# A change to a kernel

A Trainium2 kernel in raw Bass. Each change is traced through the code before it is run; then its result is given, and at the end why.

## The inputs

From the reference program:

~~~python
kernel_name = 'mk_perceiver_d1_seqx_r8_52d259'
~~~

The reference program's inputs, by name, type and shape:

~~~text
x: float32 [16, 32, 128]
ctx_1024: float32 [16, 512, 128]
mask_BxS2_bf1: bool [16, 512]
L0_xattn_ln1_s: float32 [128]
L0_xattn_ln1_b: float32 [128]
L0_xattn_lnc_s: float32 [128]
L0_xattn_lnc_b: float32 [128]
L0_xattn_Wq: float32 [128, 1024]
L0_xattn_Wkv: float32 [128, 2048]
L0_xattn_null_kv: float32 [2, 64]
L0_xattn_Wo: float32 [1024, 128]
L0_xattn_lno_s: float32 [128]
L0_xattn_lno_b: float32 [128]
L0_attn_w_qkv: float32 [128, 384]
L0_attn_b_qkv: float32 [384]
L0_attn_w_out: float32 [128, 128]
L0_attn_b_out: float32 [128]
L0_ffn_gate_w: float32 [128, 8]
L0_ffn_dense_1_w: float32 [8, 512, 128]
L0_ffn_dense_1_b: float32 [8, 512]
L0_ffn_dense_2_w: float32 [8, 128, 256]
L0_ffn_dense_2_b: float32 [8, 128]
~~~

## The kernel

This version passes the check below. Parts that the changes do not touch are left out, as marked.

~~~python
from contextlib import ExitStack
import concourse.bass as bass
from concourse import mybir
ALU = mybir.AluOpType
ACT = mybir.ActivationFunctionType
AX = mybir.AxisListType
F32 = mybir.dt.float32
I32 = mybir.dt.int32
BF16 = mybir.dt.bfloat16
U8 = mybir.dt.uint8
P = 128
B, N, C = 16, 32, 128
M = 512
H, D = 16, 64
GB = P // N
G = B // GB
T = M // P
HG = H // GB
KC = H * D // P
LD = C // 16
LR = 32 // LD
LJ = N + 1
PADS = 64 - N
E = 8
EB = 4
PASS = ((range(0, G - 1), slice(0, (G - 1) * P)), (range(G - 1, G), slice((G - 1) * P, G * P)))
BODY_STEPS = 54
POOL_STEPS = 33
SCALE = H ** -0.5
BIG = 3e38
MAGIC = 0x5F3759DF
V_LN1S, V_LN1B, V_LNCS, V_LNCB, V_BQ, V_BK, V_BV, V_NK, V_NV = range(9)
V_B1 = 9
V_N = V_B1 + E * 4
K_ID, K_R, K_V, K_IOTA = 0, P, P + LR, 2 * P + LR
K_COLS = K_IOTA + E
def at(t, i):
    return t[i] if isinstance(i, int) else t[bass.ds(i, 1)].squeeze(0)
def col(t, i):
    return t[:, i] if isinstance(i, int) else t[:, bass.ds(i, 1)].squeeze(1)
class Chain:
    def __init__(self, eng, sem):
        self.eng, self.sem, self.n, self.base = eng, sem, 0, 0
    def link(self, ins):
        ins.then_inc(self.sem, 1)
        self.n += 1
        self.eng.wait_ge(self.sem, self.base + self.n)
    def loop(self, it, per_body):
        self.start = self.n
        self.base = it * per_body
        self.per_body = per_body
    def end(self, times):
        assert self.n - self.start == self.per_body, (self.n - self.start, self.per_body)
        self.n += (times - 1) * self.per_body
        self.base = 0
def inv_sqrt(eng, link, tmp, out, var, eps, n, stt):
    v, a = (t[:, 0:n] for t in tmp)
    link(eng.tensor_scalar(v, var, eps, None, ALU.add))
    link(eng.tensor_scalar(out.bitcast(I32), v.bitcast(I32), -0.5, float(MAGIC), ALU.mult, ALU.add))
    for _ in range(3):
        link(eng.tensor_tensor(a, out, out, ALU.mult))
        if stt:
            link(eng.scalar_tensor_tensor(a, a, -0.5, v, ALU.mult, ALU.mult))
            link(eng.scalar_tensor_tensor(out, a, 1.5, out, ALU.add, ALU.mult))
        else:
            link(eng.tensor_tensor(a, a, v, ALU.mult))
            link(eng.tensor_scalar(a, a, -0.5, 1.5, ALU.mult, ALU.add))
            link(eng.tensor_tensor(out, out, a, ALU.mult))
def perceiver(nc, x, ctx_in, mask, vec, rows, const, wqT, wkT, wvT, wv, wo, wqkv, wout, gate, w1, w2, b2, out):
    with ExitStack() as ctx:
        def sb(name, shape, dt=F32):
            return ctx.enter_context(nc.sbuf_tensor(name, shape, dt))
        def ps(name, shape=(P, 512)):
            return ctx.enter_context(nc.psum_tensor(name, list(shape), F32))
        def sem(name):
            return ctx.enter_context(nc.semaphore(name))
        X = sb("X", [P, G, C])
        VEC = sb("VEC", [P, V_N])
        ROWS = sb("ROWS", [P, 3, C])
        CON = sb("CON", [P, K_COLS])
# ... lines 81 to 89 left out
        CTX = sb("CTX", [P, B, T, C])
        MK8 = sb("MK8", [P, B, M], U8)
        MB = sb("MB", [P, 2, M], BF16)
        A = sb("A", [P, H, C])
        Bm = sb("Bm", [P, H, C])
        U = sb("U", [P, P])
        NVW = sb("NVW", [P, C])
# ... lines 97 to 101 left out
        SNR = sb("SNR", [P, B, N])
        rowtmp = sb("rowtmp", [P, G, C])
        NC = sb("NC", [P, GB, T, C])
        cnT = sb("cnT", [P, 2, M])
        QK = sb("QK", [P, GB, H, N])
        SM = sb("SM", [P, GB, HG, M])
        PT = sb("PT", [P, T, M])
        AC = sb("AC", [P, H, P])
        PNR = sb("PNR", [P, GB, N])
        PNT = sb("PNT", [P, P])
# ... lines 112 to 137 left out
        XR = sb("XR", [P, GB, LR, N])
# ... lines 139 to 143 left out
        SL = sb("SL", [P, 16, LJ])
        PL = sb("PL", [P, 16, N])
        PLT = sb("PLT", [P, 4, P])
# ... lines 147 to 163 left out
        gp2 = sb("gp2", [P, G])
        gwT = sb("gwT", [E, G * P])
        b1g = sb("b1g", [P, E, 2])
        b1v = sb("b1v", [P, E, 2])
        W1s = [sb(f"W1s{i}", [P, 2, 2, P]) for i in range(EB)]
        W2s = [sb(f"W2s{i}", [P, 2, C]) for i in range(EB)]
        for b in range(0, 2 * (E - EB), 2):
            W1s.append(CTX[:, b, :, :].rearrange("p (v i) m -> p v i m", v=2))
            W2s.append(CTX[:, b + 1, 0:2, :])
        hg, hv = [SM[:, 2 * i, 0:2, :] for i in range(2)], [SM[:, 2 * i, 2:4, :] for i in range(2)]
        hs, hT = [SM[:, 2 * i + 1, 0:2, :] for i in range(2)], [SM[:, 2 * i + 1, 2:4, :] for i in range(2)]
        pS = [ps("pS0"), ps("pS1")]
        pP = [ps("pP0"), ps("pP1")]
        pA, pC = ps("pA"), ps("pC")
        pM = [ps("pM0"), ps("pM1")]
        ld_x, ld_vec, ld_con, ld_rows = sem("ld_x"), sem("ld_vec"), sem("ld_con"), sem("ld_rows")
        ld_wq, ld_wk, ld_wvT, ld_wv, ld_wo = sem("ld_wq"), sem("ld_wk"), sem("ld_wvT"), sem("ld_wv"), sem("ld_wo")
        ld_ctx = [sem(f"ld_ctx{g}") for g in range(G)]
        ld_mask = sem("ld_mask")
        ld_loc, ld_wl = sem("ld_loc"), sem("ld_wl")
# ... lines 184 to 201 left out
        qk_ready, qk_copied = sem("qk_ready"), sem("qk_copied")
        scores_ready, shift_ready, exp_done = sem("scores_ready"), sem("shift_ready"), sem("exp_done")
        probs_normed = sem("probs_normed")
        probsT_ready, pt_copied = sem("probsT_ready"), sem("pt_copied")
        pv_ready, ac_copied, pnT_ready = sem("pv_ready"), sem("ac_copied"), sem("pnT_ready")
        out_ready, out_copied = sem("out_ready"), sem("out_copied")
        l_xn, l_xT, l_xTc = sem("l_xn"), sem("l_xT"), sem("l_xTc")
        l_q, l_k, l_v = sem("l_q"), sem("l_k"), sem("l_v")
        l_kc, l_vc = sem("l_kc"), sem("l_vc")
        pad_ready = sem("pad_ready")
        l_s, l_sub, l_exp, l_p, l_pT, l_pTc = (sem("l_s"), sem("l_sub"), sem("l_exp"), sem("l_p"), sem("l_pT"),
                                               sem("l_pTc"))
        l_s1 = sem("l_s1")
        l_o, l_oc, l_y, l_yc = sem("l_o"), sem("l_oc"), sem("l_y"), sem("l_yc")
        f_n, f_T, f_Tc, f_g, f_gc, f_gd, f_ge, f_w, f_wT, f_wTc, f_b, done = (
            sem(f"f_{n}") for n in ("n", "T", "Tc", "g", "gc", "gd", "ge", "w", "wT", "wTc", "b", "done"))
        e_h, e_hc, e_sg, e_hT, e_y, e_yc = (sem(f"e_{n}") for n in ("h", "hc", "sg", "hT", "y", "yc"))
        x1_ready, x2_ready, st_out = sem("x1_ready"), sem("x2_ready"), sem("st_out")
        def passed(eng, i):
            if not isinstance(i, int):
                eng.sem_inc(wait_passed[eng.engine], 1)
        ident = CON[:, K_ID:K_ID + P]
        block = ctx.enter_context(nc.Block())
        @block.sync
        def _(sp):
            sp.dma_start(X[:, :, :], x.rearrange("(g p) c -> p g c", p=P)).then_inc(ld_x, 16)
            sp.dma_start(VEC[:, :], vec).then_inc(ld_vec, 16)
            sp.dma_start(CON[:, :], const).then_inc(ld_con, 16)
            sp.dma_start(WqT[:, :, :], wqT.rearrange("(k p) c -> p k c", p=P)).then_inc(ld_wq, 16)
            sp.dma_start(WkT[:, :, :], wkT.rearrange("(k p) c -> p k c", p=P)).then_inc(ld_wk, 16)
            for g in range(G):
                sp.dma_start(CTX[:, GB * g:GB * (g + 1), :, :],
                             ctx_in[GB * g * M:GB * (g + 1) * M, :].rearrange("(b p t) c -> p b t c", p=P, t=T)
                             ).then_inc(ld_ctx[g], 16)
                if g == 0:
                    sp.dma_start(Wv[:, :], wv).then_inc(ld_wv, 16)
                    sp.dma_start(WvT[:, :, :], wvT.rearrange("(k p) c -> p k c", p=P)).then_inc(ld_wvT, 16)
                    sp.dma_start(Wo[:, :, :], wo.rearrange("(k p) c -> p k c", p=P)).then_inc(ld_wo, 16)
            sp.dma_start(ROWS[:, :, :], rows.broadcast_to([P, 3, C])).then_inc(ld_rows, 16)
            sp.dma_start(Wqkv[:, :], wqkv).then_inc(ld_loc, 16)
            sp.dma_start(Wout[:, :], wout).then_inc(ld_loc, 16)
            sp.dma_start(Gate[:, :], gate).then_inc(ld_loc, 16)
            sp.dma_start(B2[:, :], b2).then_inc(ld_loc, 16)
            for e in range(E):
                if e == EB:
                    sp.wait_ge(ctx_normed, 2 * GB)
                sp.dma_start(W1s[e][:, :, :, :], w1[e]).then_inc(ld_e[e], 16)
                sp.dma_start(W2s[e][:, :, :], w2[e]).then_inc(ld_e[e], 16)
            sp.wait_ge(done, 1)
            sp.dma_start(out.rearrange("(g p) c -> p g c", p=P), X[:, :, :]).then_inc(st_out, 16)
            sp.wait_ge(st_out, 16)
        @block.gpsimd
        def _(pool):
# ... lines 255 to 257 left out
            def mask_bias(b, k):
                pool.tensor_copy(MB[:, k, :], col(MK8, b)).then_inc(mask_copied, 1)
                pool.wait_ge(mask_copied, b + 1)
                passed(pool, b)
                pool.tensor_scalar(MB[:, k, :], MB[:, k, :], BIG, -BIG, ALU.mult, ALU.add).then_inc(mask_ready, 1)
            ch = Chain(pool, pool_step)
            def link(ins):
                ch.link(ins)
                passed(pool, ch.base)
            def ctx_inv(k, pairs):
                c = slice(k * T, (k + 2) * T)
                pool.wait_ge(moments_ready, pairs)
                passed(pool, pairs)
                inv_sqrt(pool, link, (cn_v, cn_a), crs[:, c], cmv[:, c, 1], 1e-6, 2 * T, False)
                link(pool.tensor_tensor(cnm[:, c], cmv[:, c, 0], crs[:, c], ALU.mult))
                pool.tensor_scalar(cnm[:, c], cnm[:, c], -1.0, None, ALU.mult).then_inc(inv_ready, 1)
            def out_norm(g):
                xr = col(X, g)
# ... lines 276 to 279 left out
                link(pool.tensor_tensor(y1[:, :], y1[:, :], ROWS[:, 1, :], ALU.add))
                pool.tensor_tensor(xr, xr, y1[:, :], ALU.add).then_inc(x1_ready, 1)
            pool.wait_ge(ld_mask, 16)
            mask_bias(0, 0)
            mask_bias(1, 1)
            def masks(b):
                for k in range(2):
                    pool.wait_ge(masked, (b + k - 1) * HG)
                    mask_bias(b + k, k)
            def body(it, first=False):
                masks(it * GB + 2)
                ctx_inv(0, it * 2 + 1)
                if not first:
                    out_norm(it - 1)
                masks(it * GB + 4)
                ctx_inv(2, it * 2 + 2)
# ... lines 296 to 305 left out
        def _(act):
            act.dma_start(MK8[:, :, :].rearrange("p b m -> p (b m)"), mask.broadcast_to([P, B * M])).then_inc(ld_mask, 16)
            def copy_cT(b, k, first=False):
# ... lines 309 to 311 left out
                act.activation(cnT[:, k % 2, :], pC[:, :], ACT.Identity, bias=VEC[:, V_LNCB:V_LNCB + 1],
                               scale=VEC[:, V_LNCS:V_LNCS + 1]).then_inc(cT_copied, 1)
            def copy_qk(g, first=False):
                for q in range(HG):
# ... lines 316 to 327 left out
            def copy_pT(b, tiles, first=False):
                for t in tiles:
                    act.wait_ge(probsT_ready, b * T + t + 1)
                    if t == 0 and not first:
                        act.wait_ge(pv_ready, b)
                    act.copy(PT[:, t, :], pP[t % 2][:, :]).then_inc(pt_copied, 1)
            def ctx_apply(g, k):
                if k % 2 == 0:
# ... lines 336 to 340 left out
                ins.then_inc(ctx_normed, 1)
            def copy_ac(b, k, reads=None):
                act.wait_ge(pv_ready, b + 1)
                if reads is not None:
                    act.wait_ge(out_ready, reads)
                act.activation(AC[:, :, N * k:N * k + N], pA[:, :].rearrange("p (h i) -> p h i", h=H), ACT.Identity,
                               bias=VEC[:, V_LNCB:V_LNCB + 1], scale=VEC[:, V_LNCS:V_LNCS + 1]).then_inc(ac_copied, 1)
            def copy_out(g):
                act.wait_ge(out_ready, g + 1)
                act.copy(OUT1[:, :], pC[:, 0:C]).then_inc(out_copied, 1)
            def copy_xgT(g):
                act.wait_ge(l_xT, g + 1)
                act.copy(xgT[:, :], pC[:, 0:P])
                act.copy(XR[:, :, :, :], pC[:, 0:P].rearrange("p (b i) -> p b i", b=GB).unsqueeze(2)
                         .broadcast_to([P, GB, LR, N])).then_inc(l_xTc, 1)
            def local_qk(g):
                act.wait_ge(l_k, g + 1)
                act.activation(qT[:, :], pM[0][:, 0:P], ACT.Identity, bias=qbias[:, :], scale=LD ** -0.5)
                for r in range(LR):
                    ins = act.activation(Kbd[:, :, r, 0:N], pM[0][:, P:2 * P].rearrange("p (b i) -> p b i", b=GB),
                                         ACT.Identity, bias=kbias[:, r:r + 1], scale=CON[:, K_R + r:K_R + r + 1])
                ins.then_inc(l_kc, 1)
            def local_exp(g):
                act.wait_ge(l_sub, g + 1)
                act.activation(SL[:, :, :], SL[:, :, :], ACT.Exp).then_inc(l_exp, 1)
            def copy_plT(g):
                act.wait_ge(l_pT, g + 1)
                act.copy(PLT[:, :, :].rearrange("p a b -> p (a b)"), pM[0][:, :]).then_inc(l_pTc, 1)
# ... lines 369 to 375 left out
            for q in range(H // 4):
                act.wait_ge(wA_ready, q + 1)
                copy_heads(A, (pP, pS), q, wA_copied)
            act.wait_ge(xT_ready, 1)
            act.activation(xnT[:, :], pM[1][:, :], ACT.Identity, bias=VEC[:, V_LN1B:V_LN1B + 1],
                           scale=VEC[:, V_LN1S:V_LN1S + 1]).then_inc(xT_copied, 1)
            act.wait_ge(sn_ready, 1)
            act.copy(sn_pad[:, :], pM[0][:, :]).then_inc(sn_copied, 1)
            copy_qk(0, True)
            copy_cT(0, 0, True)
            for q in range(H // 4):
                act.wait_ge(wB_ready, q + 1)
                copy_heads(Bm, (pP, pM), q, wB_copied)
            exps(0, 0)
            copy_cT(1, 1, True)
# ... lines 391 to 393 left out
            def body(it, first=False, last=False):
                for k in range(GB):
                    b = it * GB + k
                    ahead = HG if k < 2 else HG - 1
                    if not (first and k == 0):
                        copy_ac(b - 1, (k - 1) % GB, it if k == 1 and not first else None)
                    if k == 2 and not first:
                        copy_xgT(it - 1)
                    if not (last and k == GB - 1):
                        exps(b + 1, (k + 1) % GB, range(ahead))
                    if not (first and k == 0 or last and k > 0):
                        ctx_apply(it + (k + 3) // GB, (k + 3) % GB)
                    if k == 0 and not first:
                        copy_out(it - 1)
                    if k == 1 and not last:
                        copy_qk(it + 1)
                    copy_pT(b, (0, 1), first and k == 0)
                    if not (last and k == GB - 1):
                        exps(b + 1, (k + 1) % GB, range(ahead, HG))
                    if k == 2 and not first:
                        local_qk(it - 1)
                    if not (last and k > 0):
                        copy_cT(b + 3, k + 1)
                    copy_pT(b, (2,))
                    if k == 3 and not first:
                        copy_plT(it - 1)
                    copy_pT(b, (3,))
                    if k == 2 and not first:
                        local_exp(it - 1)
            act.wait_ge(pad_ready, 1)
            body(0, first=True)
            with act.Fori(1, G - 1) as it:
                body(it)
            body(G - 1, last=True)
            copy_ac(B - 1, GB - 1)
            copy_out(G - 1)
            def copy_fnT(p):
                act.wait_ge(f_T, p + 1)
                act.copy(fnT[:, PASS[p][1]], (pA, pC)[p][:, 0:len(PASS[p][0]) * P]).then_inc(f_Tc, 1)
            def gelu(n):
                toks = PASS[0][1]
                for i in range(2):
                    act.wait_ge(e_hc, n * 2 + i + 1)
                    act.activation(hs[n % 2][:, i, toks], hg[n % 2][:, i, toks], ACT.Gelu_apprx_sigmoid).then_inc(e_sg, 1)
            def gelu2(n, odd):
                toks = PASS[1][1]
                act.wait_ge(e_hc, n * 2 + 2)
                act.activation(hs[odd][:, :, toks], hg[odd][:, :, toks], ACT.Gelu_apprx_sigmoid).then_inc(e_sg, 2)
            def gate_exp(p):
                act.wait_ge(f_gd, p + 1)
                gs = slice(PASS[p][0][0], PASS[p][0][-1] + 1)
                act.activation(gp2[:, gs], gd[:, gs], ACT.Exp).then_inc(f_ge, 1)
            copy_fnT(0)
            gelu(0)
            copy_xgT(G - 1)
            gate_exp(0)
            gelu(1)
            local_qk(G - 1)
            gelu(2)
            gelu(3)
            local_exp(G - 1)
            gelu(4)
            gelu(5)
            copy_plT(G - 1)
            gelu(6)
            gelu(7)
            copy_fnT(1)
            gate_exp(1)
            gelu2(E, 0)
            gelu2(E + 1, 1)
            act.wait_ge(f_wT, 1)
            act.copy(gwT[:, :], pM[0][0:E, :]).then_inc(f_wTc, 1)
            with act.Fori(1, E // 2) as it:
                for odd in range(2):
                    gelu2(it * 2 + E + odd, odd)
        @block.tensor
        def _(pe):
            def head_products(L, R, banks, q, done):
                for a in range(2):
                    for e in range(2):
                        ins = pe.matmul(banks[q % 2][e][:, a * C:(a + 1) * C], L[64 * e:64 * e + 64, 2 * q + a, :],
                                        R[64 * e:64 * e + 64, 2 * q + a, :], start=True, stop=True)
                ins.then_inc(done, 1)
            pe.wait_ge(ld_wq, 16)
# ... lines 478 to 482 left out
            for q in range(H // 4):
                if q >= 2:
                    pe.wait_ge(wA_copied, q - 1)
                head_products(WqT, WkT, (pP, pS), q, wA_ready)
            pe.wait_ge(x_normed, 1)
            pe.wait_ge(ld_con, 16)
# ... lines 489 to 509 left out
            def scores(b, k, g, quartets=range(HG), first=False):
# ... lines 511 to 514 left out
                for q in quartets:
                    if not (first and q < 2):
                        pe.wait_ge(masked, b * HG + q - 1)
                    pe.matmul(pS[q % 2][:, :], QK[:, k, 4 * q:4 * q + 4, :].rearrange("p h i -> p (h i)"),
                              cnT[:, k % 2, :], start=True, stop=True).then_inc(scores_ready, 1)
            def probs_T(b, k, t, first=False):
# ... lines 521 to 594 left out
            def local_pT(g):
                pe.wait_ge(l_p, g + 1)
                for r in range(4):
                    ins = pe.transpose(pM[0][:, r * P:(r + 1) * P],
                                       PL[:, 4 * r:4 * r + 4, :].rearrange("p h j -> p (h j)"), ident)
                ins.then_inc(l_pT, 1)
            def local_pv(g):
                pe.wait_ge(l_pTc, g + 1)
                passed(pe, g)
                for b in range(GB):
                    for r in range(4):
                        ins = pe.matmul(pM[1][32 * r:32 * r + 32, N * b:N * b + N], Vbd[:, b, 32 * r:32 * r + 32],
                                        PLT[:, r, N * b:N * b + N], start=True, stop=True)
                ins.then_inc(l_o, 1)
            def local_out(g):
                pe.wait_ge(l_oc, g + 1)
                pe.matmul(pM[1][:, P:2 * P], oT[:, :], Wout[:, :], start=True, stop=True).then_inc(l_y, 1)
            def body(it, first=False, last=False):
                for k in range(GB):
                    b = it * GB + k
                    if not (last and k >= GB - 2):
                        scores(b + 2, (k + 2) % GB, it + (k + 2) // GB, range(0, 2))
                    probs_T(b, k, 0, first and k == 0)
                    if not (last and k >= GB - 2):
                        scores(b + 2, (k + 2) % GB, it + (k + 2) // GB, range(2, HG))
                    if k == 0 and not first:
                        project(it - 1, b + 3)
                    if k == 1 and not last:
                        qk(it + 1)
                    if k == 2 and not first:
                        local_qkv(it - 1)
                    probs_T(b, k, 1, first and k == 0)
                    if not (last and k > 0):
                        if k == 0 and not first:
                            pe.wait_ge(out_copied, it)
                        if k == 2 and not first:
                            pe.wait_ge(l_xTc, it)
                        ctx_T(b + 3, (k + 3) % GB)
                    probs_T(b, k, 2)
                    pv(b, k, 0, first and k == 0)
                    if k == 3 and not first:
                        local_pT(it - 1)
                    probs_T(b, k, 3)
                    pv(b, k, 1)
                    if k == 2 and not first:
                        local_scores(it - 1)
                    if k == 3 and not first:
                        local_pv(it - 1)
                    pv(b, k, 2)
                    if k == 3 and not first:
                        local_out(it - 1)
                    pv(b, k, 3)
                    if k == 1 and not first:
                        local_T(it - 1, B if last else b + 4)
# ... lines 649 to 654 left out
            def gate(p):
                groups, toks = PASS[p]
                bank = (pA, pC)[p]
                pe.wait_ge(f_n, p + 1)
                for i, g in enumerate(groups):
                    ins = pe.transpose(bank[:, i * P:(i + 1) * P], fn[:, g, :], ident)
                ins.then_inc(f_T, 1)
                pe.wait_ge(f_Tc, p + 1)
                for i, g in enumerate(groups):
                    ins = pe.matmul(bank[:, 384 + i * E:384 + (i + 1) * E], fnT[:, g * P:(g + 1) * P], Gate[:, :],
                                    start=True, stop=True)
                ins.then_inc(f_g, 1)
            def hidden(n):
                pe.wait_ge(ld_e[n], 32)
                for i in range(2):
                    if n:
                        pe.wait_ge(e_hc, n * 2 + i - 1)
                    for v in range(2):
                        ins = pe.matmul((pS, pP)[i][v][:, PASS[0][1]], W1s[n][:, v, i, :], fnT[:, PASS[0][1]],
                                        start=True, stop=True)
                    ins.then_inc(e_h, 1)
            def hidden2(n):
                pe.wait_ge(e_hc, max(n - 1, E) * 2)
                for i in range(2):
                    for v in range(2):
                        ins = pe.matmul((pS, pP)[n % 2][v][:, i * P:(i + 1) * P], W1s[n - E][:, v, i, :],
                                        fnT[:, PASS[1][1]], start=True, stop=True)
                ins.then_inc(e_h, 2)
            def down(p, n):
                pe.wait_ge(e_hT, n * 2 + 2)
                if n:
                    pe.wait_ge(e_yc, n - p * (n > E))
                if n == 0 or n == E + 1:
                    pe.wait_ge(f_gc, p + 1)
                bank = pC if p and n % 2 else pA
                for g in PASS[p][0]:
                    for i in range(2):
                        ins = pe.matmul(bank[:, g * C:(g + 1) * C], hT[n % 2][:, i, g * P:(g + 1) * P],
                                        W2s[n % E][:, i, :], start=(i == 0), stop=(i == 1))
                ins.then_inc(e_y, 1)
            pe.wait_ge(ac_copied, B)
            gate(0)
# ... lines 697 to 704 left out
            hidden(3)
            down(0, 2)
            local_scores(G - 1)
            hidden(4)
            down(0, 3)
            hidden(5)
            down(0, 4)
            local_pT(G - 1)
            hidden(6)
            down(0, 5)
            local_pv(G - 1)
            hidden(7)
            local_out(G - 1)
            down(0, 6)
            gate(1)
            hidden2(E)
            down(0, E - 1)
            for e in range(1, E):
                hidden2(E + e)
                if e == 3:
                    pe.wait_ge(f_w, 2)
                    for g in range(G):
                        ins = pe.transpose(pM[0][0:E, g * P:(g + 1) * P], gw[:, g, :], ident)
                    ins.then_inc(f_wT, 1)
                if e == 5:
                    pe.wait_ge(f_wTc, 1)
                    for g in range(G):
                        ins = pe.matmul(pM[1][:, g * C:(g + 1) * C], gwT[:, g * P:(g + 1) * P], B2[:, :],
                                        start=True, stop=True)
                    ins.then_inc(f_b, 1)
                down(1, E + e - 1)
            down(1, 2 * E - 1)
        @block.vector
        def _(dve):
# ... lines 739 to 760 left out
            dve.wait_ge(blk_zero, 3)
            place(NKblk, lambda e, kp: VEC[64 * e:64 * e + 64, V_NK:V_NK + 1].broadcast_to([64, 4]), nk_placed)
            dve.wait_ge(ld_x, 16)
            link(norm_rows(lambda g: rowtmp[:, g, :], lambda g: X[:, g, :], 1e-5, G))
            norm_rows(lambda g: rowtmp[:, g, :], lambda g: rowtmp[:, g, :], 1e-6, G).then_inc(x_normed, 1)
            def ctx_stats(g, k):
                passed(dve, g)
                for t in range(T):
                    src = CTX[:, GB * g + k, t, :] if isinstance(g, int) else col(CTX, g * GB + k)[:, t, :]
                    ins = dve.bn_stats(cstat[:, k * T + t, :], src)
                return ins
# ... lines 772 to 795 left out
            def mask_max(b, k):
# ... lines 797 to 807 left out
                dve.scalar_tensor_tensor(snm[:, k, :], null, SCALE, negm[:, k, :], ALU.mult,
                                         ALU.add).then_inc(shift_ready, 1)
            def sums(b, k):
                dve.wait_ge(exp_done, (b + 1) * (HG + 1))
# ... lines 812 to 817 left out
            def local_norm1(g):
                dve.wait_ge(out_copied, g + 1)
                passed(dve, g)
                link(dve.bn_stats(ostat[:, :], OUT1[:, :]))
                passed(dve, g)
                link(dve.bn_aggr(omv[:, :], ostat[:, :]))
                inv_sqrt(dve, link, (nt_v, nt_a), ors[:, :], omv[:, 1:2], 1e-6, 1, True)
                dve.sem_inc(out_inv, 1)
            def local_norm2(g):
                xr = col(X, g)
                dve.wait_ge(x1_ready, g + 1)
                norm_rows(lambda _: xg[:, :], lambda _: xr, 1e-5, 1).then_inc(l_xn, 1)
            def local_v(g):
                dve.wait_ge(l_v, g + 1)
                dve.tensor_tensor(Vbd[:, :, :], pM[1][:, :].rearrange("p (b c) -> p b c", b=GB),
                                  CON[:, K_V:K_V + C].unsqueeze(1).broadcast_to([P, GB, C]), ALU.mult).then_inc(l_vc, 1)
            def local_max(g):
                dve.wait_ge(l_s1, g * 2 + 2)
                views = [pM[i][:, 0:2 * LR * LJ].rearrange("p (h j) -> p h j", j=LJ) for i in range(2)]
                for i in range(2):
                    ins = dve.tensor_reduce(lmax[:, 8 * i:8 * i + 8], views[i], AX.X, ALU.max)
                link(ins)
                for i in range(2):
                    ins = dve.tensor_tensor(SL[:, 8 * i:8 * i + 8, :], views[i],
                                            lmax[:, 8 * i:8 * i + 8].unsqueeze(2).broadcast_to([P, 8, LJ]),
                                            ALU.subtract)
                ins.then_inc(l_sub, 1)
            def local_probs(g):
                dve.wait_ge(l_exp, g + 1)
                link(dve.tensor_scalar(SL[:, :, N:LJ], SL[:, :, N:LJ], float(PADS), None, ALU.mult))
                link(dve.tensor_reduce(lden[:, :], SL[:, :, :], AX.X, ALU.add))
                link(dve.reciprocal(lrec[:, :], lden[:, :]))
                dve.tensor_tensor(PL[:, :, :], SL[:, :, 0:N], lrec[:, :].unsqueeze(2).broadcast_to([P, 16, N]),
                                  ALU.mult).then_inc(l_p, 1)
            def local_o(g):
                dve.wait_ge(l_o, g + 1)
                dve.tensor_scalar(oT[:, :], pM[1][:, 0:P], VEC[:, V_BV:V_BV + 1], None, ALU.add).then_inc(l_oc, 1)
            def local_add(g):
                xr = col(X, g)
                dve.wait_ge(l_y, g + 1)
                link(dve.tensor_tensor(xr, xr, pM[1][:, P:2 * P], ALU.add))
                link(dve.tensor_tensor(xr, xr, ROWS[:, 2, :], ALU.add))
            mask_max(0, 0)
            first_norm(2)
            mask_max(1, 1)
            sums(0, 0)
            for g in range(1, G):
                dve.wait_ge(ld_ctx[g], 16)
            dve.wait_ge(ld_rows, 16)
            dve.tensor_scalar(qbias[:, :], VEC[:, V_BQ:V_BQ + 1], LD ** -0.5, None, ALU.mult)
            link(dve.tensor_scalar(kbias[:, :], CON[:, K_R:K_R + LR], VEC[:, V_BK:V_BK + 1], None, ALU.mult))
            for b in range(GB):
                ins = dve.tensor_copy(Kbd[:, b, :, N], kbias[:, :])
            ins.then_inc(pad_ready, 1)
            def body(it, first=False, last=False):
                for k in range(GB):
                    b = it * GB + k
                    if not (last and k >= GB - 2):
                        mask_max(b + 2, (k + 2) % GB)
                    if k == 2 and not first:
                        local_v(it - 1)
                    if k == 3 and not first:
                        local_probs(it - 1)
                    if k == GB - 1:
                        if not first:
                            dve.wait_ge(out_ready, it)
                        dve.transpose(PNT[:, :], PNR[:, :, :].rearrange("p k g -> p (k g)")).then_inc(pnT_ready, 1)
                        dve.wait_ge(pnT_ready, it + 1)
                    if not last and k == 0:
                        ctx_moments(it + 1, 0).then_inc(moments_ready, 1)
                    if not (last and k == GB - 1):
                        sums(b + 1, (k + 1) % GB)
                    if k == 1 and not first:
                        local_norm2(it - 1)
                    if not last and k == 1:
                        ctx_moments(it + 1, 2).then_inc(moments_ready, 1)
                    if k == 0 and not first:
                        local_norm1(it - 1)
                    if k == 2 and not first:
                        local_max(it - 1)
                    if k == 3 and not first:
                        local_o(it - 1)
                        local_add(it - 1)
# ... lines 901 to 906 left out
            def ffn_norm(groups):
                norm_rows(lambda i: fn[:, groups[i], :], lambda i: X[:, groups[i], :], 1e-5,
                          len(groups)).then_inc(f_n, 1)
            def gate_best(p):
                gs = slice(PASS[p][0][0], PASS[p][0][-1] + 1)
                n = gs.stop - gs.start
                dve.wait_ge(f_g, p + 1)
                ins = dve.tensor_copy(gt[:, gs, :].rearrange("p g e -> p (g e)"), (pA, pC)[p][:, 384:384 + n * E])
                ins.then_inc(f_gc, 1)
                dve.wait_ge(f_gc, p + 1)
                def first_best(src, m, one_hot):
                    link(dve.tensor_reduce(m[:, gs], src[:, gs, :], AX.X, ALU.max))
                    link(dve.tensor_tensor(g_a[:, gs, :], src[:, gs, :], over_experts(m, gs), ALU.is_equal))
                    link(dve.tensor_tensor(g_a[:, gs, :], g_a[:, gs, :],
                                           CON[:, K_IOTA:K_IOTA + E].unsqueeze(1).broadcast_to([P, n, E]), ALU.mult))
                    link(dve.tensor_reduce(gi[:, gs], g_a[:, gs, :], AX.X, ALU.max))
                    link(dve.tensor_tensor(one_hot[:, gs, :], g_a[:, gs, :], over_experts(gi, gs), ALU.is_equal))
                first_best(gt, gm1, g_is1)
                link(dve.scalar_tensor_tensor(g_rest[:, gs, :], g_is1[:, gs, :], -BIG, gt[:, gs, :], ALU.mult, ALU.add))
                first_best(g_rest, gm2, g_is2)
                dve.tensor_tensor(gd[:, gs], gm2[:, gs], gm1[:, gs], ALU.subtract).then_inc(f_gd, 1)
            def over_experts(t, gs):
                return t[:, gs].unsqueeze(2).broadcast_to([P, gs.stop - gs.start, E])
            def gate_weights(p):
                gs = slice(PASS[p][0][0], PASS[p][0][-1] + 1)
                dve.wait_ge(f_ge, p + 1)
                link(dve.tensor_scalar(gp1[:, gs], gp2[:, gs], 1.0, None, ALU.add))
                link(dve.reciprocal(gp1[:, gs], gp1[:, gs]))
                link(dve.tensor_tensor(gp2[:, gs], gp2[:, gs], gp1[:, gs], ALU.mult))
                link(dve.tensor_tensor(g_is1[:, gs, :], g_is1[:, gs, :], over_experts(gp1, gs), ALU.mult))
                link(dve.tensor_tensor(g_is2[:, gs, :], g_is2[:, gs, :], over_experts(gp2, gs), ALU.mult))
                dve.tensor_tensor(gw[:, gs, :], g_is1[:, gs, :], g_is2[:, gs, :], ALU.add).then_inc(f_w, 1)
                dve.wait_ge(f_w, p + 1)
            def clip(n):
                toks = PASS[0][1]
                for i in range(2):
                    dve.wait_ge(e_h, n * 2 + i + 1)
                    if i == 0 and n >= 2:
                        dve.wait_ge(e_hT, n * 2 - 2)
                    dve.tensor_scalar(hg[n % 2][:, i, toks], (pS, pP)[i][0][:, toks], b1g[:, n, i:i + 1], 9.0, ALU.add,
                                      ALU.min)
                    dve.tensor_scalar(hv[n % 2][:, i, toks], (pS, pP)[i][1][:, toks], b1v[:, n, i:i + 1], -8.0,
                                      ALU.add, ALU.max).then_inc(e_hc, 1)
            def clip2(n, e, odd):
                toks = PASS[1][1]
                dve.wait_ge(e_h, n * 2 + 2)
                dve.wait_ge(e_hT, n * 2 - 2)
                for i in range(2):
                    bank = slice(i * P, (i + 1) * P)
                    dve.tensor_scalar(hg[odd][:, i, toks], (pS, pP)[odd][0][:, bank], col(b1g, e)[:, i:i + 1], 9.0,
                                      ALU.add, ALU.min)
                    dve.tensor_scalar(hv[odd][:, i, toks], (pS, pP)[odd][1][:, bank], col(b1v, e)[:, i:i + 1], -8.0,
                                      ALU.add, ALU.max).then_inc(e_hc, 1)
            def swiglu(n):
                toks = PASS[0][1]
                dve.wait_ge(e_hc, n * 2 + 2)
                for i in range(2):
                    dve.wait_ge(e_sg, n * 2 + i + 1)
                    if i == 0 and n >= 2:
                        dve.wait_ge(e_y, n - 1)
                    dve.scalar_tensor_tensor(hT[n % 2][:, i, toks], hv[n % 2][:, i, toks], 10.0, hs[n % 2][:, i, toks],
                                             ALU.min, ALU.mult).then_inc(e_hT, 1)
            def swiglu2(n, odd):
                toks = PASS[1][1]
                dve.wait_ge(e_sg, n * 2 + 2)
                dve.wait_ge(e_y, n - 1)
                dve.scalar_tensor_tensor(hT[odd][:, :, toks], hv[odd][:, :, toks], 10.0, hs[odd][:, :, toks],
                                         ALU.min, ALU.mult).then_inc(e_hT, 2)
            def add_expert(p, n, e, bank=pA):
                dve.wait_ge(e_y, n + 1)
                if not (isinstance(n, int) and n == 0):
                    dve.wait_ge(e_yc, n)
                for g in PASS[p][0]:
                    ins = dve.scalar_tensor_tensor(X[:, g, :], bank[:, g * C:(g + 1) * C],
                                                   col(gw.rearrange("p g e -> p e g"), e)[:, g:g + 1], X[:, g, :],
                                                   ALU.mult, ALU.add)
                ins.then_inc(e_yc, 1)
            def expert_step(e):
                clip(e)
                add_expert(0, e - 1, e - 1)
                swiglu(e)
            ffn_norm(PASS[0][0])
            b1 = VEC[:, V_B1:V_B1 + 4 * E].rearrange("p (e v i) -> p e v i", v=2, i=2)
            dve.tensor_copy(b1g[:, :, :], b1[:, :, 0, :])
            link(dve.tensor_scalar(b1v[:, :, :], b1[:, :, 1, :], 1.0, None, ALU.add))
            local_norm1(G - 1)
            clip(0)
            local_norm2(G - 1)
            swiglu(0)
            gate_best(0)
            clip(1)
            gate_weights(0)
            add_expert(0, 0, 0)
            swiglu(1)
            local_v(G - 1)
            expert_step(2)
            expert_step(3)
            local_max(G - 1)
            expert_step(4)
            local_probs(G - 1)
            expert_step(5)
            expert_step(6)
            local_o(G - 1)
            clip(E - 1)
            local_add(G - 1)
            ffn_norm(PASS[1][0])
            add_expert(0, E - 2, E - 2)
            swiglu(E - 1)
            gate_best(1)
            clip2(E, 0, 0)
            add_expert(0, E - 1, E - 1)
            gate_weights(1)
            clip2(E + 1, 1, 1)
            swiglu2(E, 0)
            with dve.Fori(0, E // 2 - 1) as it:
                for j in range(2):
                    e = it * 2 + 1 + j
                    clip2(e + E + 1, e + 1, j)
                    swiglu2(e + E, 1 - j)
                    add_expert(1, e + E - 1, e - 1, (pA, pC)[j])
            swiglu2(2 * E - 1, 1)
            add_expert(1, 2 * E - 2, E - 2, pA)
            add_expert(1, 2 * E - 1, E - 1, pC)
            dve.wait_ge(e_yc, 2 * E)
            dve.wait_ge(f_b, 1)
            dve.tensor_tensor(X[:, :, :].rearrange("p g c -> p (g c)"), X[:, :, :].rearrange("p g c -> p (g c)"),
                              pM[1][:, :], ALU.add).then_inc(done, 1)
def kernel(**inputs):
    import numpy as np
    import concourse.bacc as bacc
    from concourse.bass_utils import run_bass_kernel_spmd as run
    a = {n: np.asarray(v) for n, v in inputs.items()}
    wq, wkv, wo = a["L0_xattn_Wq"], a["L0_xattn_Wkv"], a["L0_xattn_Wo"]
    nk, nv = a["L0_xattn_null_kv"]
    bqkv = a["L0_attn_b_qkv"].reshape(3, C)
    b1 = a["L0_ffn_dense_1_b"].reshape(E, 2, P, 2).transpose(2, 0, 3, 1).reshape(P, 4 * E)
    vec = np.concatenate([np.stack([a["L0_xattn_ln1_s"], a["L0_xattn_ln1_b"], a["L0_xattn_lnc_s"], a["L0_xattn_lnc_b"],
                                    bqkv[0], bqkv[1], bqkv[2], np.concatenate([nk, nk]), np.concatenate([nv, nv])],
                                   axis=1), b1], axis=1)
    rows = np.stack([a["L0_xattn_lno_s"], a["L0_xattn_lno_b"], a["L0_attn_b_out"]])[None]
    ch = np.arange(P)
    const = np.zeros((P, K_COLS), np.float32)
    const[:, K_ID:K_ID + P] = np.eye(P)
    const[:, K_R:K_R + LR] = (ch[:, None] // LD) % LR == np.arange(LR)[None]
    const[:, K_V:K_V + C] = ch[:, None] // N == (ch[None] // LD) % LR
    const[:, K_IOTA:K_IOTA + E] = E - np.arange(E)
    w1 = a["L0_ffn_dense_1_w"].reshape(E, 2, P, 2, C).transpose(0, 4, 3, 1, 2)
# ... lines 1054 to 1063 left out
    aps = [nc.dram_tensor(n, v.shape, mybir.dt.from_np(v.dtype), kind="ExternalInput").ap() for n, v in arrays.items()]
    out = nc.dram_tensor("out_dram", (B * N, C), F32, kind="ExternalOutput").ap()
# ... lines 1066 to 1069 left out
~~~

## The check

Each version is built for the chip and then run in the instruction-level simulator with its race detector on. The run must end, and the outputs must be finite and agree with the reference within bounds. A version can fail by a data race, a semaphore race, a deadlock, NaN or inf, wrong values, a read of memory that it has not written, or a refusal by the build. The simulator fills memory that was never written with NaN and refuses most reads of bytes that still belong to an earlier tile.

## Change 1, to the kernel above

~~~diff
--- before.py
+++ after.py
@@ -1,4 +1,5 @@
 from contextlib import ExitStack
+from math import exp
 import concourse.bass as bass
 from concourse import mybir
 ALU = mybir.AluOpType
@@ -27,6 +28,8 @@
 BODY_STEPS = 54
 POOL_STEPS = 33
 SCALE = H ** -0.5
+ALPHA, LIMIT = 1.702, 9.0
+TOP = LIMIT / (1 + exp(-ALPHA * LIMIT))
 BIG = 3e38
 MAGIC = 0x5F3759DF
 V_LN1S, V_LN1B, V_LNCS, V_LNCB, V_BQ, V_BK, V_BV, V_NK, V_NV = range(9)
@@ -170,8 +173,7 @@
         for b in range(0, 2 * (E - EB), 2):
             W1s.append(CTX[:, b, :, :].rearrange("p (v i) m -> p v i m", v=2))
             W2s.append(CTX[:, b + 1, 0:2, :])
-        hg, hv = [SM[:, 2 * i, 0:2, :] for i in range(2)], [SM[:, 2 * i, 2:4, :] for i in range(2)]
-        hs, hT = [SM[:, 2 * i + 1, 0:2, :] for i in range(2)], [SM[:, 2 * i + 1, 2:4, :] for i in range(2)]
+        hs, hv, hT = ([SM[:, 2 * i + j // 2, j % 2 * 2:j % 2 * 2 + 2, :] for i in range(2)] for j in range(3))
         pS = [ps("pS0"), ps("pS1")]
         pP = [ps("pP0"), ps("pP1")]
         pA, pC = ps("pA"), ps("pC")
@@ -208,14 +210,14 @@
         l_xn, l_xT, l_xTc = sem("l_xn"), sem("l_xT"), sem("l_xTc")
         l_q, l_k, l_v = sem("l_q"), sem("l_k"), sem("l_v")
         l_kc, l_vc = sem("l_kc"), sem("l_vc")
-        pad_ready = sem("pad_ready")
+        biases_ready = sem("biases_ready")
         l_s, l_sub, l_exp, l_p, l_pT, l_pTc = (sem("l_s"), sem("l_sub"), sem("l_exp"), sem("l_p"), sem("l_pT"),
                                                sem("l_pTc"))
         l_s1 = sem("l_s1")
         l_o, l_oc, l_y, l_yc = sem("l_o"), sem("l_oc"), sem("l_y"), sem("l_yc")
         f_n, f_T, f_Tc, f_g, f_gc, f_gd, f_ge, f_w, f_wT, f_wTc, f_b, done = (
             sem(f"f_{n}") for n in ("n", "T", "Tc", "g", "gc", "gd", "ge", "w", "wT", "wTc", "b", "done"))
-        e_h, e_hc, e_sg, e_hT, e_y, e_yc = (sem(f"e_{n}") for n in ("h", "hc", "sg", "hT", "y", "yc"))
+        e_h, e_act, e_clip, e_hT, e_y, e_yc = (sem(f"e_{n}") for n in ("h", "act", "clip", "hT", "y", "yc"))
         x1_ready, x2_ready, st_out = sem("x1_ready"), sem("x2_ready"), sem("st_out")
         def passed(eng, i):
             if not isinstance(i, int):
@@ -420,7 +422,7 @@
                     copy_pT(b, (3,))
                     if k == 2 and not first:
                         local_exp(it - 1)
-            act.wait_ge(pad_ready, 1)
+            act.wait_ge(biases_ready, 1)
             body(0, first=True)
             with act.Fori(1, G - 1) as it:
                 body(it)
@@ -430,42 +432,53 @@
             def copy_fnT(p):
                 act.wait_ge(f_T, p + 1)
                 act.copy(fnT[:, PASS[p][1]], (pA, pC)[p][:, 0:len(PASS[p][0]) * P]).then_inc(f_Tc, 1)
-            def gelu(n):
+            def activate(n):
                 toks = PASS[0][1]
+                if n >= 2:
+                    act.wait_ge(e_hT, n * 2 - 2)
                 for i in range(2):
-                    act.wait_ge(e_hc, n * 2 + i + 1)
-                    act.activation(hs[n % 2][:, i, toks], hg[n % 2][:, i, toks], ACT.Gelu_apprx_sigmoid).then_inc(e_sg, 1)
-            def gelu2(n, odd):
+                    act.wait_ge(e_h, n * 2 + i + 1)
+                    act.activation(hs[n % 2][:, i, toks], (pS, pP)[i][0][:, toks], ACT.Gelu_apprx_sigmoid,
+                                   bias=b1g[:, n, i:i + 1])
+                    act.activation(hv[n % 2][:, i, toks], (pS, pP)[i][1][:, toks], ACT.Identity,
+                                   bias=b1v[:, n, i:i + 1]).then_inc(e_act, 1)
+            def activate2(n, e, odd):
                 toks = PASS[1][1]
-                act.wait_ge(e_hc, n * 2 + 2)
-                act.activation(hs[odd][:, :, toks], hg[odd][:, :, toks], ACT.Gelu_apprx_sigmoid).then_inc(e_sg, 2)
+                act.wait_ge(e_hT, n * 2 - 2)
+                act.wait_ge(e_h, n * 2 + 2)
+                for i in range(2):
+                    bank = slice(i * P, (i + 1) * P)
+                    act.activation(hs[odd][:, i, toks], (pS, pP)[odd][0][:, bank], ACT.Gelu_apprx_sigmoid,
+                                   bias=col(b1g, e)[:, i:i + 1])
+                    act.activation(hv[odd][:, i, toks], (pS, pP)[odd][1][:, bank], ACT.Identity,
+                                   bias=col(b1v, e)[:, i:i + 1]).then_inc(e_act, 1)
             def gate_exp(p):
                 act.wait_ge(f_gd, p + 1)
                 gs = slice(PASS[p][0][0], PASS[p][0][-1] + 1)
                 act.activation(gp2[:, gs], gd[:, gs], ACT.Exp).then_inc(f_ge, 1)
             copy_fnT(0)
-            gelu(0)
+            activate(0)
             copy_xgT(G - 1)
             gate_exp(0)
-            gelu(1)
+            activate(1)
             local_qk(G - 1)
-            gelu(2)
-            gelu(3)
+            activate(2)
+            activate(3)
             local_exp(G - 1)
-            gelu(4)
-            gelu(5)
+            activate(4)
+            activate(5)
             copy_plT(G - 1)
-            gelu(6)
-            gelu(7)
+            activate(6)
+            activate(7)
             copy_fnT(1)
             gate_exp(1)
-            gelu2(E, 0)
-            gelu2(E + 1, 1)
+            activate2(E, 0, 0)
+            activate2(E + 1, 1, 1)
             act.wait_ge(f_wT, 1)
             act.copy(gwT[:, :], pM[0][0:E, :]).then_inc(f_wTc, 1)
             with act.Fori(1, E // 2) as it:
                 for odd in range(2):
-                    gelu2(it * 2 + E + odd, odd)
+                    activate2(it * 2 + E + odd, it * 2 + odd, odd)
         @block.tensor
         def _(pe):
             def head_products(L, R, banks, q, done):
@@ -668,13 +681,13 @@
                 pe.wait_ge(ld_e[n], 32)
                 for i in range(2):
                     if n:
-                        pe.wait_ge(e_hc, n * 2 + i - 1)
+                        pe.wait_ge(e_act, n * 2 + i - 1)
                     for v in range(2):
                         ins = pe.matmul((pS, pP)[i][v][:, PASS[0][1]], W1s[n][:, v, i, :], fnT[:, PASS[0][1]],
                                         start=True, stop=True)
                     ins.then_inc(e_h, 1)
             def hidden2(n):
-                pe.wait_ge(e_hc, max(n - 1, E) * 2)
+                pe.wait_ge(e_act, max(n - 1, E) * 2)
                 for i in range(2):
                     for v in range(2):
                         ins = pe.matmul((pS, pP)[n % 2][v][:, i * P:(i + 1) * P], W1s[n - E][:, v, i, :],
@@ -711,16 +724,18 @@
             down(0, 4)
             local_pT(G - 1)
             hidden(6)
+            local_pv(G - 1)
             down(0, 5)
-            local_pv(G - 1)
+            local_out(G - 1)
             hidden(7)
-            local_out(G - 1)
             down(0, 6)
             gate(1)
             hidden2(E)
             down(0, E - 1)
+            hidden2(E + 1)
             for e in range(1, E):
-                hidden2(E + e)
+                if e < E - 1:
+                    hidden2(E + e + 1)
                 if e == 3:
                     pe.wait_ge(f_w, 2)
                     for g in range(G):
@@ -864,11 +879,14 @@
             for g in range(1, G):
                 dve.wait_ge(ld_ctx[g], 16)
             dve.wait_ge(ld_rows, 16)
+            b1 = VEC[:, V_B1:V_B1 + 4 * E].rearrange("p (e v i) -> p e v i", v=2, i=2)
+            dve.tensor_copy(b1g[:, :, :], b1[:, :, 0, :])
+            dve.tensor_scalar(b1v[:, :, :], b1[:, :, 1, :], 1.0, None, ALU.add)
             dve.tensor_scalar(qbias[:, :], VEC[:, V_BQ:V_BQ + 1], LD ** -0.5, None, ALU.mult)
             link(dve.tensor_scalar(kbias[:, :], CON[:, K_R:K_R + LR], VEC[:, V_BK:V_BK + 1], None, ALU.mult))
             for b in range(GB):
                 ins = dve.tensor_copy(Kbd[:, b, :, N], kbias[:, :])
-            ins.then_inc(pad_ready, 1)
+            ins.then_inc(biases_ready, 1)
             def body(it, first=False, last=False):
                 for k in range(GB):
                     b = it * GB + k
@@ -937,40 +955,26 @@
                 link(dve.tensor_tensor(g_is2[:, gs, :], g_is2[:, gs, :], over_experts(gp2, gs), ALU.mult))
                 dve.tensor_tensor(gw[:, gs, :], g_is1[:, gs, :], g_is2[:, gs, :], ALU.add).then_inc(f_w, 1)
                 dve.wait_ge(f_w, p + 1)
-            def clip(n):
+            def swiglu(n):
                 toks = PASS[0][1]
                 for i in range(2):
-                    dve.wait_ge(e_h, n * 2 + i + 1)
-                    if i == 0 and n >= 2:
-                        dve.wait_ge(e_hT, n * 2 - 2)
-                    dve.tensor_scalar(hg[n % 2][:, i, toks], (pS, pP)[i][0][:, toks], b1g[:, n, i:i + 1], 9.0, ALU.add,
-                                      ALU.min)
-                    dve.tensor_scalar(hv[n % 2][:, i, toks], (pS, pP)[i][1][:, toks], b1v[:, n, i:i + 1], -8.0,
-                                      ALU.add, ALU.max).then_inc(e_hc, 1)
-            def clip2(n, e, odd):
-                toks = PASS[1][1]
-                dve.wait_ge(e_h, n * 2 + 2)
-                dve.wait_ge(e_hT, n * 2 - 2)
+                    dve.wait_ge(e_act, n * 2 + i + 1)
+                    dve.tensor_scalar(hv[n % 2][:, i, toks], hv[n % 2][:, i, toks], 1 - LIMIT, 1 + LIMIT, ALU.max,
+                                      ALU.min).then_inc(e_clip, 1)
                 for i in range(2):
-                    bank = slice(i * P, (i + 1) * P)
-                    dve.tensor_scalar(hg[odd][:, i, toks], (pS, pP)[odd][0][:, bank], col(b1g, e)[:, i:i + 1], 9.0,
-                                      ALU.add, ALU.min)
-                    dve.tensor_scalar(hv[odd][:, i, toks], (pS, pP)[odd][1][:, bank], col(b1v, e)[:, i:i + 1], -8.0,
-                                      ALU.add, ALU.max).then_inc(e_hc, 1)
-            def swiglu(n):
-                toks = PASS[0][1]
-                dve.wait_ge(e_hc, n * 2 + 2)
-                for i in range(2):
-                    dve.wait_ge(e_sg, n * 2 + i + 1)
+                    dve.wait_ge(e_clip, n * 2 + i + 1)
                     if i == 0 and n >= 2:
                         dve.wait_ge(e_y, n - 1)
-                    dve.scalar_tensor_tensor(hT[n % 2][:, i, toks], hv[n % 2][:, i, toks], 10.0, hs[n % 2][:, i, toks],
+                    dve.scalar_tensor_tensor(hT[n % 2][:, i, toks], hs[n % 2][:, i, toks], TOP, hv[n % 2][:, i, toks],
                                              ALU.min, ALU.mult).then_inc(e_hT, 1)
             def swiglu2(n, odd):
                 toks = PASS[1][1]
-                dve.wait_ge(e_sg, n * 2 + 2)
+                dve.wait_ge(e_act, n * 2 + 2)
+                dve.tensor_scalar(hv[odd][:, :, toks], hv[odd][:, :, toks], 1 - LIMIT, 1 + LIMIT, ALU.max,
+                                  ALU.min).then_inc(e_clip, 2)
+                dve.wait_ge(e_clip, n * 2 + 2)
                 dve.wait_ge(e_y, n - 1)
-                dve.scalar_tensor_tensor(hT[odd][:, :, toks], hv[odd][:, :, toks], 10.0, hs[odd][:, :, toks],
+                dve.scalar_tensor_tensor(hT[odd][:, :, toks], hs[odd][:, :, toks], TOP, hv[odd][:, :, toks],
                                          ALU.min, ALU.mult).then_inc(e_hT, 2)
             def add_expert(p, n, e, bank=pA):
                 dve.wait_ge(e_y, n + 1)
@@ -981,47 +985,39 @@
                                                    col(gw.rearrange("p g e -> p e g"), e)[:, g:g + 1], X[:, g, :],
                                                    ALU.mult, ALU.add)
                 ins.then_inc(e_yc, 1)
-            def expert_step(e):
-                clip(e)
-                add_expert(0, e - 1, e - 1)
-                swiglu(e)
             ffn_norm(PASS[0][0])
-            b1 = VEC[:, V_B1:V_B1 + 4 * E].rearrange("p (e v i) -> p e v i", v=2, i=2)
-            dve.tensor_copy(b1g[:, :, :], b1[:, :, 0, :])
-            link(dve.tensor_scalar(b1v[:, :, :], b1[:, :, 1, :], 1.0, None, ALU.add))
             local_norm1(G - 1)
-            clip(0)
+            gate_best(0)
+            swiglu(0)
             local_norm2(G - 1)
-            swiglu(0)
-            gate_best(0)
-            clip(1)
             gate_weights(0)
+            swiglu(1)
             add_expert(0, 0, 0)
-            swiglu(1)
             local_v(G - 1)
-            expert_step(2)
-            expert_step(3)
+            swiglu(2)
+            add_expert(0, 1, 1)
+            swiglu(3)
+            add_expert(0, 2, 2)
             local_max(G - 1)
-            expert_step(4)
+            swiglu(4)
+            add_expert(0, 3, 3)
             local_probs(G - 1)
-            expert_step(5)
-            expert_step(6)
+            swiglu(5)
+            add_expert(0, 4, 4)
             local_o(G - 1)
-            clip(E - 1)
+            swiglu(6)
+            add_expert(0, 5, 5)
             local_add(G - 1)
             ffn_norm(PASS[1][0])
-            add_expert(0, E - 2, E - 2)
-            swiglu(E - 1)
+            swiglu(7)
+            add_expert(0, 6, 6)
             gate_best(1)
-            clip2(E, 0, 0)
-            add_expert(0, E - 1, E - 1)
+            add_expert(0, 7, 7)
             gate_weights(1)
-            clip2(E + 1, 1, 1)
             swiglu2(E, 0)
             with dve.Fori(0, E // 2 - 1) as it:
                 for j in range(2):
                     e = it * 2 + 1 + j
-                    clip2(e + E + 1, e + 1, j)
                     swiglu2(e + E, 1 - j)
                     add_expert(1, e + E - 1, e - 1, (pA, pC)[j])
             swiglu2(2 * E - 1, 1)
~~~

### Trace

1. Hunks in order.
- Import of `exp`, constants `ALPHA`, `LIMIT`, `TOP`.
- `hs`, `hv`, `hT` are re-cut from `SM`; `hg` goes.
- `pad_ready` becomes `biases_ready`; `e_hc`, `e_sg` become `e_act`, `e_clip`.
- ScalarE: `gelu`/`gelu2` become `activate`/`activate2`, reading `pS`/`pP` with `b1g`/`b1v` as bias and writing `hs`, `hv`.
- TensorE: `hidden`/`hidden2` wait on `e_act`; `local_pv` and `local_out` move earlier; `hidden2(E + 1)` is hoisted and the loop issues `hidden2(E + e + 1)`.
- VectorE: `b1g`/`b1v` are built before the body; `clip`, `clip2`, `expert_step` go; `swiglu`/`swiglu2` clip in place; the tail is reordered.

2. Slots. For j = 0, 1, 2 the index is `2 * i + j // 2` and the start is `j % 2 * 2`. So hs[0] = SM[:,0,0:2], hv[0] = SM[:,0,2:4], hT[0] = SM[:,1,0:2]; i = 1 gives rows 2 and 3. Nothing overlaps.

3. Arithmetic. Is a clip after the gelu the same as one before? x·sigmoid(1.702x) rises for positive x and is negative below zero, so min with `TOP`, its value at 9, equals the gelu of min(x, 9). The linear half had max -8 then min 10; now `1 - LIMIT` = -8 and `1 + LIMIT` = 10. Equal up to rounding.

4. Biases. Does ScalarE read `b1g`/`b1v` before they exist? VectorE writes both, then issues `kbias` and the Kbd copies, the last with `.then_inc(biases_ready, 1)`. ScalarE runs `act.wait_ge(biases_ready, 1)` before `body(0, first=True)`. The Trainium skill's VectorE page describes a pipeline flush after each op before the next starts, so the increment follows both writes. The removed `link` around `b1v` took its own wait with it, but its consumer now sits on another engine behind `biases_ready`. VEC was read earlier by `place(NKblk, ...)`. Operands are legal: ScalarE reads PSUM, and a [128,1] bias is a pointer operand.

5. Pass 0 reuse. `activate(n)` for n >= 2 waits e_hT 2n-2, which `swiglu(n-2)` completes: n = 2 waits 2, n = 7 waits 12. That covers hs and hv. `hidden(n)` waits e_act 2n+i-1: n = 1 waits 1 then 2, so bank pair i has been read by `activate(n-1)`. In `swiglu`, hT waits `e_y, n - 1`, which is down(n-2). The in-place clip is followed by a wait on `e_clip`. No missing edge here.

6. First VectorE tail trips. Lines 697 to 704 are left out, so the places of hidden(0) to hidden(2), and of the local_T and local_qkv calls, are not printed; no finding rests on them. From hidden(3): swiglu(3) needs activate(3), e_h 8; add 2 needs down(0, 2), e_hT 6 and e_yc 2, both reached. `local_max` needs local_scores, which follows down(0, 2).

7. Moved `local_pv`. Can it block hidden(7)? It waits l_pTc from copy_plT, which follows activate(5); that needs e_h 12 (hidden(5)) and e_hT 8. l_pT comes from local_pT, before hidden(6), needing l_p from local_probs, which VectorE reaches before swiglu(5). `local_out` needs l_oc from `local_o`, issued after add 4, whose down(0, 4) precedes. add 5 needs down(0, 5), e_hT 12, e_yc 5; it precedes local_out. This stretch flows.

8. Hand-over to pass 1. activate(7) takes e_act to 16. hidden2(8) waits max(7,8)*2 = 16. down(0, 7) needs e_hT 16 and e_yc 7, both supplied by swiglu(7) and add 6. hidden2(9) waits 16 and fills the pP banks, while hidden2(8) used pS. All four banks have been read by then.

9. Pass 1 loop on TensorE, new form.
- e = 1: hidden2(10) waits `max(9, 8) * 2` = 18; then down(1, 8).
- e = 2: hidden2(11) waits 20; then down(1, 9).
- e = 3: hidden2(12) waits 22; only after it come `pe.wait_ge(f_w, 2)` and the gw transposes with `ins.then_inc(f_wT, 1)`.

10. ScalarE over the same span: `activate2(E, 0, 0)` takes e_act from 16 to 18 and `activate2(E + 1, 1, 1)` to 20. Next is `act.wait_ge(f_wT, 1)`, then the gwT copy, and only then `with act.Fori(1, E // 2) as it:`, whose first call is activate2(10), the one that would bring e_act to 22.

11. Do these two wait on each other? TensorE at e = 3 stands at e_act >= 22 while e_act is 20. ScalarE stands at f_wT >= 1 while f_wT is 0. The only f_wT increment is behind hidden2(12) in TensorE's program, and the only increments of e_act past 20 are behind the f_wT wait in ScalarE's. In the old text e = 3 issued hidden2(11), waiting 20, which VectorE's clip2(9) met; the one-expert advance raised the need to 22, and the move to ScalarE put its supply behind f_wT. This is a closed cycle.

12. Could the queue break it? A wait holds TensorE's stream, and the transposes stand after hidden2(12)'s matmuls. The skill allows only weight loads to be pulled ahead; the matmuls keep program order. VectorE supplies neither count: after add_expert(1, 8, ...) it reaches swiglu2(10), waiting e_act 22, and stops too. Sync waits `done` for ever.

13. Remaining places. swiglu2(8) waits e_y 7, freeing hT[0]; swiglu2(9) waits e_y 8. down(1, 9) is the first into pC columns 384:512 and waits f_gc 2, after gate_best(1) has copied the logits. hidden2(10) overwrites pS only after e_act 18. No race appears before the stall.

14. Weighing. The cycle between `pe.wait_ge(e_act, ...)` = 22 and `act.wait_ge(f_wT, 1)` holds on every schedule, and the printed memory accesses before it are ordered. The forecast is a run that stops in pass 1 at the fifth expert's hidden product, with ScalarE, TensorE and VectorE all waiting.

Verdict before the run: it deadlocks (chance of passing: 3 in 100).

### Result

The version deadlocked.

~~~text
DeadlockException: Deadlock detected!
simulate(): machine quiescent with 30 timeline(s) still parked — deadlock:
  Core 0: ACT waits for PE, PE waits for ACT.
  The program has branches, so an instruction said to be still to come may never run.
  Core 0: ACT is stuck at I-1109 (TensorCopy, kernel.py:478): f_wT (Sem199) is 0 and must be >= 1. PE I-2370 (Matmult, kernel.py:742) would add 1, but com
~~~

## Trying a fix

Step 11 found this cycle: the message's ACT TensorCopy, stuck with `f_wT` at 0 and needing 1, is the `gwT` copy. PE I-2370 is the last `gw` transpose, held behind hidden2(12). The transposes must precede that product, so they belong at `e == 2`.

~~~diff
--- before.py
+++ after.py
@@ -737,5 +737,5 @@
                 if e < E - 1:
                     hidden2(E + e + 1)
-                if e == 3:
+                if e == 2:
                     pe.wait_ge(f_w, 2)
                     for g in range(G):
~~~

At e = 2, hidden2(11) needs e_act 20, which ScalarE supplies before its f_wT wait. down(1, 8) already needed swiglu2(8), which follows gate_weights(1), so f_w 2 is met. ScalarE then enters its loop and supplies 22 for hidden2(12). The later counts also close. The remaining risk is a fault hidden by the stall, notably the new in-loop wait on e_clip, so a pass is likely but not certain. Chance of passing: 86 in 100.

The patched version passed the check.

The run confirms that the cycle is gone and that no fault behind it shows, the in-loop `e_clip` wait included; the patched version was not run on a chip. The patch cures the fault, adds no wait and gives up nothing of the change: the block only moves ahead of `down(1, 9)` and `hidden2(12)`. "The transposes must precede that product, so they belong at `e == 2`" is too strong on both counts. The block could also stand at `e == 3` ahead of `hidden2(12)`, or ScalarE could run `activate2(10)` ahead of its `f_wT` wait (neither was run).

## Why change 1 failed

The rule comes from the code: each engine runs its own program in order, so two waits whose only suppliers stand behind each other never end. Before the change the supply for the hidden products that stand ahead of the `gw` transposes came from VectorE's clips, and those clips did not wait for the transposes.

A chip would hang too (not run): the Trainium skill's page on hangs lists unsatisfiable semaphore waits as a cause.

The trace in hindsight. The forecast of the deadlock was right, by the real cause; steps 9 to 11 decided it, and their counts hold on a recount.

Step 4 rests on weak ground: it closes the `b1g`/`b1v` order by the pipeline flush, which the Trainium skill's VectorE page calls a start-to-start gap and not a data-visibility fence. The patched version keeps these lines, and it passed the race detector; that settles nothing about the chip.

Step 6 rightly left hidden(0) to hidden(2) open as unprinted. The result settles that stretch for the simulator, since the run reached the `f_wT` wait.

To carry over. When a loop is shifted to issue one product earlier, or the engine supplying its wait changes, recompute the awaited count at every one-off step inside the loop and check that the supplier is not itself waiting for that step.
